# A change to a kernel

A Trainium2 kernel in raw Bass. Each change is traced through the code before it is run; then its result is given, and at the end why.

## The inputs

From the reference program:

~~~python
kernel_name = 'mk_xattn_ffn_d1_seqx_r2_4e2d91'
~~~

The reference program's inputs, by name, type and shape:

~~~text
x: float32 [8, 512, 2048]
ctx_4096: float32 [8, 512, 2048]
L0_xattn_Wt: float32 [512, 512]
L0_xattn_Wp: float32 [512, 512]
L0_xattn_Wg: float32 [512, 512]
L0_xattn_Wz: float32 [512, 64]
L0_xattn_gn_w: float32 [512]
L0_xattn_gn_b: float32 [512]
L0_ffn_up: float32 [16, 128, 512]
L0_ffn_down: float32 [16, 512, 128]
L0_ffn_perm: int32 [2048]
~~~

## The kernel

This version passes the check below. Parts that the changes do not touch are left out, as marked.

~~~python
from collections import Counter, defaultdict
from contextlib import ExitStack
import concourse.bass as bass
from concourse import mybir
F32 = mybir.dt.float32
F32R = mybir.dt.float32r
I32 = mybir.dt.int32
U32 = mybir.dt.uint32
ALU = mybir.AluOpType
ACT = mybir.ActivationFunctionType
AXIS = mybir.AxisListType
B = 8
C = 512
D = 2048
P = 128
NT = C // P
W = 512
NQ = D // W
ND = D // P
NM = 4
# ... lines 21 to 33 stand in the diff
S_LOAD = (-13, -10, -7, -2.8, -1, 3.2, 4.8, 6.8)
YHEADS = {1: (8, 9), 2: (4, 5, 6, 7)}
S_FIRST = ((-5.9, -4.9, -3.9, -2.9), (-9.9, -7.9, -5.9, -3.9))
S_LATE = {4: 2.55, 5: 2.8, 6: 3.3, 7: 4.4}
def units(i):
# ... lines 39 to 42 left out
    half = [8 * (i % 2) + h for h in range(8)]
    if i == 2:
        half = half[6:] + half[:6]
    ws = [(h, [i - 2, i - 1]) for h in half]
    if i == B - 1:
        rest = [8 * ((i + 1) % 2) + h for h in range(8)]
# ... lines 49 to 55 stand in the diff
        self.at = {}
    def up(self, signal, *key, sem=None, by=1):
        sem = sem or signal
        assert (signal, *key) not in self.at, (signal, key)
        self.n[sem] += by
        self.at[(signal, *key)] = (sem, self.n[sem])
        return (sem, self.n[sem])
    def dma(self, signal, *key, sem=None, count=1):
        return self.up(signal, *key, sem=sem, by=16 * count)
def plan():
    n = Counts()
    at, order, free, slot = n.at, [], {}, {}
# ... lines 68 to 70 left out
    def put(t, stage, *a):
        tasks.append((t, len(tasks), stage, a))
    def take(*buffers):
        return [t for k in buffers for t in held.pop(k, [])]
    def give(token, *buffers):
        for k in buffers:
            held[k].append(token)
    def ring(what, size):
        k = nxt[what] % size
        nxt[what] += 1
        return k
# ... lines 82 to 91 left out
    def load_s(i, j):
# ... lines 93 to 96 left out
        n.dma("s", i, j, sem=f"raw{k}", count=2)
# ... lines 98 to 115 left out
    def load_x(i, ct):
        free["x", i, ct] = take(("X", ct))
        n.dma("x", i, ct, sem=f"xin{ct}")
# ... lines 119 to 143 left out
    def y_lo(i, q):
# ... lines 145 to 166 left out
    def spread_sum(i):
        free["sb", i] = take(("FB", SBT))
        n.dma("sb", i, sem="sbt")
# ... lines 170 to 209 left out
    def load_wpl(i):
        u = parts(i)[1]
        free["wpll", i] = take(("R", u, 0), ("R", u, 1))
        n.dma("wpll", i)
        order.append(("load_wpl", i))
# ... lines 215 to 222 stand in the diff
            n.dma("wg", i, sem="wgl")
        order.append(("load_wg", i))
    def keep_wg():
        n.dma("wgk", count=2)
        order.append(("keep_wg",))
    def v_mm(i, ot):
        free["v", i, ot] = take(("PP", ot // 2, ot % 2))
        t = n.up("vmm", i, ot)
        if ot == blocks(i) - 1:
            u = parts(i)[1]
            give(t, ("HX",), ("R", 0, 0), ("R", 0, 1))
            give(t, *([("R", u, 0), ("R", u, 1)] if i else [("G", 0), ("G", 1)]))
        order.append(("v_mm", i, ot))
    def v_att(i, ot):
        if ot == 0:
            free["att", i] = take(("att",))
# ... lines 239 to 245 stand in the diff
        n.dma("ab", r, count=2)
        order.append(("load_ab", r))
    def ab_hi(r):
        free["abh", r] = take(("HX",))
# ... lines 250 to 257 left out
    def m_mm(r, e):
        free["mm", r, e] = take(*banks(2), *banks(3))
        t = n.up("mmm", r, e)
        if e:
            give(t, ("HX",), ("G", 0), ("G", 1))
        order.append(("m_mm", r, e))
    def m_ev(r, e, pr):
        free["mst", r, e, pr] = take(*[("FB", k) for k in STAGE[e, pr]])
# ... lines 266 to 310 stand in the diff
    def g_bank(i):
        return (3, 1) if i == 0 else (1, 1)
    def g_mean_mm(i):
        free["gm", i] = take(("PP", *g_bank(i)))
        give(n.up("gmm", i, 0), ("att",), *([("half",)] if i >= LOCAL else []))
# ... lines 316 to 320 left out
    def g_var_mm(i):
        n.up("gmm", i, 1)
        order.append(("g_var_mm", i))
    def g_var_a(i):
# ... lines 325 to 327 left out
    def g_root(i):
# ... lines 329 to 331 left out
    def g_var_b(i):
# ... lines 333 to 337 left out
    def mean_x1(i):
# ... lines 339 to 387 left out
    def xln2(i, ct, half=None):
# ... lines 389 to 412 left out
    def load_raw(h):
        sem = f"rh{h}" if h in YHEADS[1] + YHEADS[2] else f"rw{h % 2}"
# ... lines 415 to 444 left out
    def g_lo(f, b):
# ... lines 446 to 479 left out
    def scatter(f, b, h):
        k = slot["fb", f]
        give(n.dma("sc", f, sem=f"sc{k}"), ("FB", k))
# ... lines 483 to 499 left out
    def load_wp():
        k = slot["wp"] = ring("raw", NRAW)
        free["wp"] = take(("raw", k))
        n.dma("wp", sem=f"raw{k}")
# ... lines 504 to 514 left out
        for pr in range(2):
# ... lines 516 to 533 left out
    for pr in range(2):
        put(10.5 + 0.1 * pr, fold_hi, pr)
        put(10.7 + 0.1 * pr, fold_lo, pr)
    for k, h in enumerate((10, 11, 12, 13, 14, 15, 0, 1, 2, 3)):
        t = 17 + 1.8 * k
        put(t, load_raw, h)
# ... lines 540 to 546 stand in the diff
    kept = []
    for i in range(B):
        s0 = base[i]
        nb = blocks(i)
        local = i >= LOCAL
        y0, v0, f0 = s0 + 16, s0 + 32, s0 + 32 + nb
        first = i == 0
# ... lines 554 to 569 left out
        for q in range(NQ):
            for ct in range(NT):
                t = s0 + 6 + 2.1 * ct + 0.4 * q + (1.9 if ct == 3 else 0)
                t = 10.4 + 1.4 * ct + 0.22 * q if first else s0 + 11 + 2.1 * ct + 0.5 * q if i == 1 else t
                put(t, bn_x, i, ct, q)
        if first:
            for ct in range(NT):
                put(5.4 + 1.7 * ct, load_x, i, ct)
        put(y0 + 2.2 + late, aggr_x, i)
# ... lines 579 to 588 stand in the diff
                put(y0 - 1.5 + 2.4 * q + 0.5 * ct + 2 * late, add_c, i, q, ct)
        put(y0 + 5.8 + late, sum_c, i)
        put(y0 + 5.9 + late, store_sum, i)
        put(y0 + (7.1 if local else 7.6 + late), spread_sum, i)
        for c1 in range(NT):
# ... lines 594 to 617 stand in the diff
            for e in range(2):
                put(s0 + 8.4 + 1.2 * e, m_mm, r, e)
                for pr in range(2):
                    t = s0 + 8.8 + 1.2 * (e + pr * e) + 0.05 * pr
# ... lines 622 to 631 left out
        if i:
            put(s0 + 12.5 if i > LOCAL else y0 + 1, load_wph, i)
            put(y0 + 12.1, load_wpl, i)
        for ot in range(nb):
# ... lines 636 to 657 stand in the diff
        put(e + 0.9, shift_x1, i)
        put(e + 1.8, turn_sd, i)
        put(e + 1.9, store_sd, i)
        put(f0 + 43 if last else f0 + 29.5 if i == 0 else e + 5, spread_sd, i)
        for ct in range(NT):
            for half in range(2 if last else 0):
# ... lines 664 to 676 left out
        for g, (b, h, x) in enumerate(gs):
            lead = f0 + 2 * g
            tg = max(lead - 6.5, v0 - 1)
            if i == 1 and g < 3:
                tg = v0 - 3.6 + 0.1 * g
            elif g == 0:
                tg = y0 + 7.9 if i == 2 else v0 - 3
            elif 1 < i < B - 1 and g == 1:
# ... lines 685 to 691 stand in the diff
                left = 2 * end - kk
                tu = f0 + (kk - 1 if kk else -1)
                td = f0 + kk + 1.5
                if left < 3:
                    td = f0 + 2 * end + (-0.5 * left if last else (1.5, 0)[left - 1])
# ... lines 697 to 716 left out
    for t, _, stage, a in sorted(tasks, key=lambda t: t[:2]):
# ... lines 718 to 721 left out
class Passed:
    def __init__(self, engine, sems):
        self.engine, self.sems, self.seen = engine, sems, {}
    def wait_ge(self, sem, value):
        if self.seen.get(sem, 0) < value:
            self.seen[sem] = value
            self.engine.wait_ge(self.sems[sem], value)
# ... lines 729 to 731 left out
def build_in(nc, ctx, x, cx, xT, cT, Wt, WpT, Wg, WpS, WgS, WzT, gnw, gnb, up, down, perm, outs):
    def sb(name, shape, dt=F32):
        return ctx.enter_context(nc.sbuf_tensor(name, shape, dt))
    def f32(ap):
        return ap.bitcast(F32)
    order, at, free, slot, total = plan()
    S = {name: ctx.enter_context(nc.semaphore("s_" + name)) for name in total}
    PP = [ctx.enter_context(nc.psum_tensor(f"PP{k}", [P, 2, 512], F32)) for k in range(4)]
# ... lines 740 to 742 left out
    HX = sb("HX", [P, 4, 512], F32R)
    RAW = [sb(f"RAW{k}", [P, 4, 512]) for k in range(NRAW)]
# ... lines 745 to 748 left out
    FB = sb("FB", [P, NFB, 512])
    SMM = sb("SMM", [P, 4, 512])
    SM = [SMM[:, 2 * k:2 * k + 2, :].rearrange("p a n -> p (a n)").rearrange("p (r k c) -> p k r c", r=4, k=2)
# ... lines 752 to 760 stand in the diff
    gb = sb("gb", [P, NT])
    half = sb("half", [P, 2, NT])
# ... lines 763 to 770 left out
    rs = sb("rs", [P, 3, NT])
# ... lines 772 to 781 left out
    gm = sb("gm", [P, 2, NT])
    sm = sb("sm", [P, 6, NT])
# ... lines 784 to 790 stand in the diff
    vq_d = nc.dram_tensor("vq_scratch", [B, 4, 2, P], F32, kind="Internal")
    def cols(k):
# ... lines 793 to 798 left out
    def s_bank(c1):
        return PP[c1 // 2][:, c1 % 2, :]
# ... lines 801 to 805 left out
    def h_tile(f, p, lo):
        name, *k = slot["h", f, p]
        if name == "HX":
            return HX[:, 2 * lo:2 * lo + 2, :]
        return R[k[0]][:, 4 * k[1] + 2 * lo:4 * k[1] + 2 * lo + 2, :]
    def rows_of(f):
        return FB[:, slot["fb", f], :]
    def w_tile(w):
        return R[2][:, 4 * (w - 2):4 * (w - 2) + 4, :] if w in (2, 3) else WW[w % 2]
# ... lines 815 to 823 stand in the diff
        name, k = slot["tb", i, q][0]
        t = FB[:, 0:4, :] if name == "FB" else SMM[:] if name == "SM" else RAW[k][:]
# ... lines 826 to 832 left out
    def tensor(eng):
        pe = Passed(eng, S)
        for stage, *a in order:
# ... lines 836 to 904 left out
            elif stage == "g_mean_mm":
                i = a[0]
                for t in free["gm", i]:
                    pe.wait_ge(*t)
                pe.wait_ge(*at["avg", 3])
                pe.wait_ge(*at["mvy", i, NT])
# ... lines 911 to 919 stand in the diff
                pe.wait_ge(*at["gst", i, "sum"])
                eng.matmul(g_bank(i)[:, 8:12], avg[:], sm[:, 2, :], start=True, stop=True).then_inc(S["gmm"], 1)
# ... lines 922 to 927 left out
                g, wt, pp = G[f % 2], w_tile(w), PP[slot["up", f, p]]
# ... lines 929 to 952 left out
    def scalar(eng):
        act = Passed(eng, S)
        for stage, *a in order:
            if stage == "fold_hi":
                pr = a[0]
                act.wait_ge(*at["wc", pr])
                eng.copy(WC[:, 0, 2 * pr:2 * pr + 2, :], PP[2 + pr][:]).then_inc(S["wch"], 1)
            elif stage == "ab_hi":
                r = a[0]
                act.wait_ge(*at["ab", r])
                for t in free["abh", r]:
                    act.wait_ge(*t)
                eng.copy(HX[:], FB[:, 2:6, :]).then_inc(S["abh"], 1)
            elif stage == "m_ev":
# ... lines 967 to 971 left out
                eng.copy(FB[:, k:k + 2, :], PP[2 + pr][:]).then_inc(S["mev"], 1)
            elif stage == "wp_hi":
                act.wait_ge(*at["wp",])
                eng.copy(HX[:], RAW[slot["wp"]][:]).then_inc(S["wph"], 1)
# ... lines 976 to 981 left out
            elif stage == "y_hi":
# ... lines 983 to 986 left out
                eng.copy(R[slot["y", i, q]][:, 0:4, :], RAW[slot["c", i, q]][:]).then_inc(S["yhi"], 1)
            elif stage == "row_c":
# ... lines 989 to 995 left out
                eng.activation(FB[:, CJ, :], RAW[slot["c", i, q]][:, ct, :], ACT.Identity, scale=1.0,
                               accum_out=sxc[:, ct, q:q + 1]).then_inc(S["cs"], 1)
            elif stage == "y_ev":
# ... lines 999 to 1002 left out
                eng.copy(Z[:, 2 * pr:2 * pr + 2, cols(q)], PP[2 + pr][:]).then_inc(S["yev"], 1)
            elif stage == "s_evh":
                i, c1 = a
                act.wait_ge(*at["sfix", i, c1])
                act.wait_ge(*at["rs1", i])
                if c1 == 0:
                    for t in free["sev", i]:
# ... lines 1010 to 1030 stand in the diff
                cs = slice(hf * 1024, (hf + 1) * 1024)
                act.wait_ge(*at["nm1", i, 1])
                act.wait_ge(*at["x1", i, ct, hf])
# ... lines 1034 to 1042 left out
                eng.activation(junk, Z[:, ct, cs], ACT.Square, bias=nm1[:, 1, ct:ct + 1], scale=1.0,
                               accum_out=sq[:, ct, hf:hf + 1]).then_inc(S["sq"], 1)
            elif stage == "xln2":
                i, ct, half = a
# ... lines 1047 to 1050 left out
                eng.activation(Z[:, ct, cs], Z[:, ct, cs], ACT.Identity, bias=nm2[:, ct:ct + 1],
                               scale=rs[:, 1, ct:ct + 1]).then_inc(S["xln2"], 1)
# ... lines 1053 to 1066 left out
    def vector(eng):
        dve = Passed(eng, S)
        for stage, *a in order:
            if stage == "constants":
                eng.memset(half[:, 0, :], -0.5).then_inc(S["half"], 1)
                eng.memset(half[:, 1, :], 0.5).then_inc(S["half"], 1)
# ... lines 1073 to 1076 left out
                eng.memset(every[:], 1.0 / 64).then_inc(S["avg"], 1)
# ... lines 1078 to 1080 left out
            elif stage == "ab_lo":
# ... lines 1082 to 1085 left out
                eng.tensor_tensor(HX[64:128, 0:2, :], FB[64:128, 2:4, :], f32(HX[64:128, 0:2, :]),
                                  ALU.subtract).then_inc(S["abl"], 1)
                eng.tensor_tensor(GG[:, 2:4, :], FB[:, 4:6, :], f32(HX[:, 2:4, :]),
                                  ALU.subtract).then_inc(S["abl"], 1)
# ... lines 1090 to 1110 stand in the diff
                dve.wait_ge(*at["wch", pr])
                eng.tensor_tensor(WC[:, 1, 2 * pr:2 * pr + 2, :], PP[2 + pr][:],
                                  f32(WC[:, 0, 2 * pr:2 * pr + 2, :]), ALU.subtract).then_inc(S["wcl"], 1)
# ... lines 1114 to 1117 left out
            elif stage == "aggr_x":
# ... lines 1119 to 1127 left out
                eng.tensor_scalar(nmu[:], mv1[:, :, 0], -1.0, None, ALU.mult).then_inc(S["nmu"], 1)
# ... lines 1129 to 1139 left out
            elif stage == "add_c" and a[0] == 0:
# ... lines 1141 to 1143 left out
                eng.tensor_tensor(X[:, ct, cols(q)], X[:, ct, cols(q)], RAW[slot["c", i, q]][:, ct, :],
                                  ALU.add).then_inc(S["xc"], 1)
            elif stage == "sum_c":
# ... lines 1147 to 1154 left out
                eng.tensor_reduce(colc[:, 0:NT], sxc[:], AXIS.X, ALU.add).then_inc(S["sst"], 1)
# ... lines 1156 to 1159 left out
                eng.scalar_tensor_tensor(out=scol[:], in0=mv1[:, :, 0], scalar=float(D), in1=colc[:, 0:NT],
                                         op0=ALU.mult, op1=ALU.add).then_inc(S["sst"], 1)
            elif stage == "s_fix":
# ... lines 1163 to 1166 left out
                bank = s_bank(c1)
                eng.scalar_tensor_tensor(out=bank, in0=FB[:, SBT, :],
                                         scalar=nmu[:, c1:c1 + 1], in1=bank, op0=ALU.mult,
                                         op1=ALU.add).then_inc(S["sfix"], 1)
# ... lines 1171 to 1178 stand in the diff
            elif stage == "bn_y":
                i, q, ot = a
                dve.wait_ge(*at["yev", i, q, ot // 2])
# ... lines 1182 to 1193 left out
            elif stage == "v_att":
                i, ot = a
                dve.wait_ge(*at["vmm", i, ot])
                dve.wait_ge(*at["wg", i])
# ... lines 1198 to 1201 left out
                eng.tensor_tensor_reduce(out=bank, in0=bank, in1=wg_tile(i, ot), scale=1.0,
                                         scalar=0.0, op0=ALU.mult, op1=ALU.add,
                                         accum_out=am[:, 0, ot:ot + 1]).then_inc(S["att"], 1)
            elif stage == "g_mean":
                i = a[0]
                gst = S["gst"]
                dve.wait_ge(*at["gmm", i, 0])
# ... lines 1209 to 1216 stand in the diff
                dve.wait_ge(*at["gst", i, "square"])
                eng.tensor_tensor(sm[:, 2, :], sm[:, 1, :], mvy[:, :, 1], ALU.add).then_inc(gst, 1)
                if i >= LOCAL:
                    dve.wait_ge(*at["gst", i, "high"])
                eng.tensor_scalar(sm[:, 3, :], gm[:, 0, :], 64.0, None, ALU.mult).then_inc(gst, 1)
            elif stage == "g_var_a":
                i = a[0]
                gst = S["gst"]
                dve.wait_ge(*at["gmm", i, 1])
                dve.wait_ge(*at["gst", i, "att"])
                eng.tensor_tensor(sm[:, 4, :], g_bank(i)[:, 8:12], sm[:, 3, :], ALU.mult).then_inc(gst, 1)
                dve.wait_ge(*at["gst", i, "va"])
                eng.tensor_tensor(sm[:, 4, :], sm[:, 4, :], sm[:, 3, :], ALU.mult).then_inc(gst, 1)
            elif stage == "g_var_b":
                i = a[0]
                gst = S["gst"]
                dve.wait_ge(*at["gpw", i, 1])
                eng.tensor_tensor(sm[:, 0, :], rs[:, 2, :], sm[:, 3, :], ALU.mult).then_inc(gst, 1)
                dve.wait_ge(*at["gst", i, "r"])
# ... lines 1236 to 1238 left out
                eng.tensor_tensor(sm[:, 5, :], sm[:, 0, :], gw[:], ALU.mult).then_inc(gst, 1)
                dve.wait_ge(*at["gst", i, "A"])
                eng.tensor_tensor(sm[:, 1, :], gm[:, 1, :], sm[:, 5, :], ALU.mult).then_inc(gst, 1)
                dve.wait_ge(*at["gst", i, "mA"])
# ... lines 1243 to 1245 left out
                eng.tensor_tensor(bc[:], gb[:], sm[:, 1, :], ALU.subtract).then_inc(gst, 1)
            elif stage == "mean_x1":
                i = a[0]
                dve.wait_ge(*at["gst", i, "A"])
                for t in free["nm1", i]:
                    dve.wait_ge(*t)
                eng.tensor_tensor(nm1[:, 0, :], sm[:, 5, :], mvy[:, :, 0], ALU.mult).then_inc(S["nm1"], 1)
                dve.wait_ge(*at["nm1", i, 0])
                eng.scalar_tensor_tensor(out=nm1[:, 1, :], in0=scol[:], scalar=-1.0 / D, in1=nm1[:, 0, :],
                                         op0=ALU.mult, op1=ALU.subtract).then_inc(S["nm1"], 1)
            elif stage == "x1_piece":
                i, ct, hf = a
                cs = slice(hf * 1024, (hf + 1) * 1024)
                dve.wait_ge(*at["gst", i, "A"])
                dve.wait_ge(*at["yev", i, NQ - 1, ct // 2])
                dve.wait_ge(*at["xc", i, NQ - 1, ct])
                eng.scalar_tensor_tensor(out=Z[:, ct, cs], in0=Z[:, ct, cs], scalar=sm[:, 5, ct:ct + 1],
                                         in1=X[:, ct, cs], op0=ALU.mult, op1=ALU.add).then_inc(S["x1"], 1)
            elif stage == "sum_sq":
# ... lines 1265 to 1268 left out
                eng.tensor_reduce(vr[:], sq[:], AXIS.X, ALU.add).then_inc(S["vr"], 1)
            elif stage == "shift_x1":
# ... lines 1271 to 1275 left out
                eng.tensor_tensor(nm2[:], nm1[:, 1, :], rs[:, 1, :], ALU.mult).then_inc(S["nm2"], 1)
# ... lines 1277 to 1279 left out
                dve.wait_ge(*at["gst", i, "bc"])
# ... lines 1281 to 1304 left out
                eng.tensor_tensor(h_tile(f, p, 1), PP[slot["up", f, p]][:], f32(h_tile(f, p, 0)),
                                  ALU.subtract).then_inc(S["hlo"], 1)
            elif stage == "add_r":
# ... lines 1308 to 1310 left out
                eng.tensor_tensor(rows_of(f), PP[1][:, f % 2, :], rows_of(f),
                                  ALU.add).then_inc(S["rr"], 1)
    def gpsimd(eng):
        pool = Passed(eng, S)
        for stage, *a in order:
            if stage == "wp_lo":
                pool.wait_ge(*at["wph",])
                eng.tensor_tensor(GG[:], RAW[slot["wp"]][:], f32(HX[:]), ALU.subtract).then_inc(S["wpl"], 1)
# ... lines 1319 to 1343 left out
            elif stage == "root_x":
                i = a[0]
                pool.wait_ge(*at["mv1", i, NT - 1])
                eng.tensor_scalar(ve[:, 0, :], mv1[:, :, 1], EPS, None, ALU.add).then_inc(S["ve1"], 1)
                pool.wait_ge(*at["ve1", i])
                pool.wait_ge(*at["half", 1])
                for t in free["rs1", i]:
                    pool.wait_ge(*t)
                eng.tensor_tensor(rs[:, 0, :], ve[:, 0, :], half[:, 0, :], ALU.pow).then_inc(S["rs1"], 1)
            elif stage == "root_x1":
                i = a[0]
                pool.wait_ge(*at["vr", i])
                eng.tensor_scalar(ve[:, 1, :], vr[:], 1.0 / D, EPS, ALU.mult, ALU.add).then_inc(S["rs2"], 1)
# ... lines 1357 to 1359 left out
                eng.tensor_tensor(rs[:, 1, :], ve[:, 1, :], half[:, 0, :], ALU.pow).then_inc(S["rs2"], 1)
# ... lines 1361 to 1363 left out
                eng.tensor_tensor(sd[:, 0, :], ve[:, 1, :], half[:, 1, :], ALU.pow).then_inc(S["rs2"], 1)
            elif stage == "g_root":
                i = a[0]
                pool.wait_ge(*at["gst", i, "vaa"])
                eng.tensor_scalar(ve[:, 2, :], sm[:, 4, :], EPS, None, ALU.add).then_inc(S["gpw"], 1)
                pool.wait_ge(*at["gpw", i, 0])
                eng.tensor_tensor(rs[:, 2, :], ve[:, 2, :], half[:, 0, :], ALU.pow).then_inc(S["gpw"], 1)
# ... lines 1371 to 1379 left out
            elif stage == "add_c" and a[0]:
                i, q, ct = a
                pool.wait_ge(*at["c", i, q])
                pool.wait_ge(*at["x", i, ct])
# ... lines 1384 to 1395 stand in the diff
                pool.wait_ge(*at["glo", f])
                pool.wait_ge(*at["sdmb", b])
                rows = rows_of(f).rearrange("p (r c) -> p r c", r=4)
                eng.tensor_tensor(rows, rows, SM[b % 2][:, 0],
                                  ALU.mult).then_inc(S["rmul"], 1)
                pool.wait_ge(*at["rmul", f])
                eng.tensor_tensor(rows, rows, SM[b % 2][:, 1],
                                  ALU.add).then_inc(S["radd"], 1)
# ... lines 1404 to 1408 left out
    def sync(eng):
        sp = Passed(eng, S)
        for stage, *a in order:
            if stage == "load_setup":
                eng.dma_start(Z[:, :, 0:C], Wt.rearrange("(t p) c -> p t c", p=P)).then_inc(S["wt"], 16)
                sp.wait_ge(*at["bd0",])
# ... lines 1415 to 1420 left out
            elif stage == "load_wp":
                for t in free["wp"]:
                    sp.wait_ge(*t)
                eng.dma_start(RAW[slot["wp"]][:], WpT.rearrange("(t p) o -> p t o", p=P)).then_inc(
                    S[f"raw{slot['wp']}"], 16)
            elif stage == "keep_wp":
                sp.wait_ge(*at["wph",])
                sp.wait_ge(*at["wpl",])
                eng.dma_start(wp_d[:, 0:4, :], f32(HX[:])).then_inc(S["wpk"], 16)
                eng.dma_start(wp_d[:, 4:8, :], f32(GG[:])).then_inc(S["wpk"], 16)
            elif stage == "load_s":
                i, j = a
                k = slot["s", i, j]
                for t in free["s", i, j]:
                    sp.wait_ge(*t)
                rows = slice(256 * j, 256 * (j + 1))
                if (i, j) == (0, 0):
                    for t, sem in enumerate((S["sfirst"], S[f"raw{k}"])):
                        for e, src in enumerate((xT, cT)):
                            eng.dma_start(RAW[k][:, 2 * e + t, :],
                                          src[i, rows, :].rearrange("(p t) c -> p t c", t=2)[:, t, :]).then_inc(sem, 16)
                    continue
                eng.dma_start(RAW[k][:, 0:2, :], xT[i, rows, :].rearrange("(p t) c -> p t c", t=2)).then_inc(
                    S[f"raw{k}"], 16)
                eng.dma_start(RAW[k][:, 2:4, :], cT[i, rows, :].rearrange("(p t) c -> p t c", t=2)).then_inc(
                    S[f"raw{k}"], 16)
            elif stage == "load_x":
                i, ct = a
                for t in free["x", i, ct]:
                    sp.wait_ge(*t)
                eng.dma_start(X[:, ct, :], x[i, part(ct), :]).then_inc(S[f"xin{ct}"], 16)
            elif stage == "load_c":
                i, q = a
                k = slot["c", i, q]
                for t in free["c", i, q]:
                    sp.wait_ge(*t)
                eng.dma_start(RAW[k][:], cx[i, :, cols(q)].rearrange("(t p) d -> p t d", p=P)).then_inc(
                    S[f"raw{k}"], 16)
            elif stage == "store_x":
                i, q = a
                sp.wait_ge(*at["tr", i, q, NT - 1])
                for r in range(4):
                    eng.dma_start(xg_rows(i, q, r), tb_part(i, q, r)).then_inc(S[f"xg{q}"], 16)
            elif stage == "load_wg":
# ... lines 1465 to 1471 stand in the diff
                    eng.dma_start(f32(HX[:, :, 256:512]), wg_d[:, :, :]).then_inc(S["wgl"], 16)
                    continue
# ... lines 1474 to 1503 stand in the diff
                sp.wait_ge(*at["wpk",])
                nc1 = blocks(a[0]) * P
                eng.dma_start(f32(HX[:, :, 0:nc1]), wp_d[:, 0:4, 0:nc1]).then_inc(S["wphl"], 16)
            elif stage == "load_wpl":
                for t in free["wpll", a[0]]:
                    sp.wait_ge(*t)
                sp.wait_ge(*at["wpk",])
                nc1 = blocks(a[0]) * P
                eng.dma_start(f32(wpl_unit(a[0])[:, 0:4, 0:nc1]), wp_d[:, 4:8, 0:nc1]).then_inc(S["wpll"], 16)
            elif stage == "load_w":
                w, h, j = a
                for t in free["w", w, j]:
                    sp.wait_ge(*t)
                sp.wait_ge(*at["wk", h])
                eng.dma_start(f32(w_tile(w)[:, 2 * j:2 * j + 2, :]), w_d[h, :, 2 * j:2 * j + 2, :]).then_inc(
                    S[f"w{w if w in (2, 3) else w % 2}{j}"], 16)
            elif stage == "store_sum":
                i = a[0]
                sp.wait_ge(*at["sst", i, "row"])
# ... lines 1523 to 1525 left out
            elif stage == "spread_sum":
                i = a[0]
                sp.wait_ge(*at["vs", i])
                for t in free["sb", i]:
                    sp.wait_ge(*t)
                eng.dma_start(FB[:, SBT, :], vs_d[i].partition_broadcast(P)).then_inc(S["sbt"], 16)
            elif stage == "store_sd":
                i = a[0]
                sp.wait_ge(*at["tsd", i])
# ... lines 1535 to 1537 left out
            elif stage == "spread_sd":
                i = a[0]
                sp.wait_ge(*at["vq", i])
                for t in free["sm", i]:
                    sp.wait_ge(*t)
# ... lines 1543 to 1555 left out
def kernel(x, ctx_4096, L0_xattn_Wt, L0_xattn_Wp, L0_xattn_Wg, L0_xattn_Wz, L0_xattn_gn_w, L0_xattn_gn_b,
# ... lines 1557 to 1563 left out
    ins = {
        "x": x, "cx": ctx_4096, "xT": np.asarray(x).transpose(0, 2, 1), "cT": np.asarray(ctx_4096).transpose(0, 2, 1),
        "Wt": L0_xattn_Wt, "WpT": np.asarray(L0_xattn_Wp).T, "Wg": L0_xattn_Wg,
        "WpS": twice(L0_xattn_Wp), "WgS": twice(L0_xattn_Wg),
        "WzT": np.asarray(L0_xattn_Wz).reshape(8, 64, 64).transpose(0, 2, 1),
# ... lines 1569 to 1575 stand in the diff
        arrays["in_" + name] = a
        args.append(nc.dram_tensor("in_" + name, a.shape, mybir.dt.from_np(a.dtype), kind="ExternalInput").ap())
    args.append([nc.dram_tensor(f"out_{b}", (2048, 512), F32, kind="ExternalOutput").ap() for b in range(8)])
# ... lines 1579 to 1583 left out
~~~

## The check

Each version is built for the chip and then run in the instruction-level simulator with its race detector on. The run must end, and the outputs must be finite and agree with the reference within bounds. A version can fail by a data race, a semaphore race, a deadlock, NaN or inf, wrong values, a read of memory that it has not written, or a refusal by the build. The simulator fills memory that was never written with NaN and refuses most reads of bytes that still belong to an earlier tile.

## Change 1, to the kernel above

~~~diff
--- before.py
+++ after.py
@@ -21,13 +21,11 @@
 EPS = 1e-5
 NRAW = 3
 NFB = 6
-TURN = [(15.9, 19.0, 22.3, 25.5)] + [(13.5, 17.7, 22.8, 30.65)] + [(13.5, 17.7, 22.2, 27.8)] * 5
+TURN = [(15.9, 19.0, 22.3, 25.5)] + [(13.5, 17.7, 22.8, 30.65)] + [(13.5, 17.7, 22.2, 27.8)] + [(13.5, 18.8, 22.6, 27.8)] * 4
 SBT = 5
 CJ = 4
 UPS = (0, 2, 3)
 LOCAL = 3
-GP = (0, 1)
-GD = (2, 3)
 STAGE = {(0, 0): (0, 1), (0, 1): (2, 3), (1, 0): (4, 5), (1, 1): (0, 1)}
 S_EARLY = ([(-1 + 0.2 * dt, 0.5 + 0.2 * dt) for dt in range(4)],
            [(2.0, 2.5), (2.25, 2.75), (3.0, 3.25), (3.5, 3.75)])
@@ -49,7 +47,9 @@
         ws = ws[:1] + [(h, [i - 1]) for h in rest] + ws[1:] + [(h, [i]) for h in range(ND)]
     return ws
 def blocks(i):
-    return NT - 2 if i >= LOCAL else NT
+    return NT - 2 if i > LOCAL else NT - 1 if i == LOCAL else NT
+def sums(i):
+    return range(2 if i == LOCAL else 0, 4)
 class Counts:
     def __init__(self):
         self.n = Counter()
@@ -215,8 +215,8 @@
     def load_wg(i):
         if i == 0:
             n.dma("wg", 0, sem="wg0")
-        elif i < LOCAL:
-            k = slot["wg", i] = slot["c", i, 3]
+        elif i <= LOCAL:
+            k = slot["wg", i] = slot["c", i, 3] if i < LOCAL else ring("raw", NRAW)
             free["wg", i] = take(("raw", k))
             n.dma("wg", i, sem=f"raw{k}")
         else:
@@ -239,7 +239,7 @@
         t = n.up("att", i, ot)
         give(t, ("PP", ot // 2, ot % 2))
         if ot == blocks(i) - 1:
-            give(t, *([("HX",)] if i >= LOCAL else [("raw", slot["wg", i])] if i else [("SM", 0), ("SM", 1)]))
+            give(t, *([("HX",)] if i > LOCAL else [("raw", slot["wg", i])] if i else [("SM", 0), ("SM", 1)]))
         order.append(("v_att", i, ot))
     def load_ab(r):
         free["ab", r] = take(*[("FB", k) for k in range(2, 6)])
@@ -266,45 +266,27 @@
         give(n.up("mev", r, e, pr), *banks(2 + pr))
         order.append(("m_ev", r, e, pr))
     def store_m(r, e, pr):
-        give(n.dma("mst", 2 * r + e, pr, sem=f"mst{e}{pr}"), *[("FB", k) for k in STAGE[e, pr]])
+        give(n.dma("mst", 2 * (1 - r) + e, pr, sem=f"mst{e}{pr}"), *[("FB", k) for k in STAGE[e, pr]])
         order.append(("store_m", r, e, pr))
-    def load_m(i, g):
-        k = slot["m", i, g] = ring("raw", NRAW)
-        free["m", i, g] = take(("raw", k))
-        n.dma("m", i, g, sem=f"raw{k}")
-        order.append(("load_m", i, g))
+    def m_tile(i, c1):
+        return c1 // 2 if i == LOCAL else c1
+    def load_m(i, j):
+        k = slot["m", i, j] = ring("raw", NRAW)
+        free["m", i, j] = take(("raw", k))
+        n.dma("m", i, j, sem=f"raw{k}")
+        order.append(("load_m", i, j))
     def s_dot(i, c1, g):
-        if (c1, g) == (0, GD[0]):
+        if (c1, g) == (0, sums(i)[0]):
             free["dot", i] = take(("dot",))
         t = n.up("dot", i, c1, g)
-        if g == GD[-1]:
+        if g == sums(i)[-1]:
             give(t, ("PP", c1 // 2, c1 % 2))
-        if c1 == NT - 1:
-            give(t, ("raw", slot["m", i, g]))
+            if c1 == NT - 1 or m_tile(i, c1) != m_tile(i, c1 + 1):
+                give(t, ("raw", slot["m", i, m_tile(i, c1)]))
         order.append(("s_dot", i, c1, g))
-    def sums_free(i):
-        if ("half", i) not in free:
-            free["half", i] = take(("half",))
-    def s_cp(i, c1):
-        if c1 == 0:
-            free["sf", i] = take(("SF",))
-        t = n.up("scp", i, c1)
-        give(t, ("PP", c1 // 2, c1 % 2))
-        if c1 == NT - 1:
-            give(t, ("rs1",))
-        order.append(("s_cp", i, c1))
-    def s_mul(i, g, c1):
-        t = n.up("smul", i, g, c1)
-        if (g, c1) == (GP[-1], NT - 1):
-            give(t, ("SF",))
-        order.append(("s_mul", i, g, c1))
-    def s_acc(i, g):
-        sums_free(i)
-        give(n.up("sacc", i, g), ("raw", slot["m", i, g]))
-        order.append(("s_acc", i, g))
     def dot_sum(i):
-        sums_free(i)
-        for g in GD:
+        free["half", i] = take(("half",))
+        for g in sums(i):
             t = n.up("dsum", i, g)
         give(t, ("dot",), ("rs1",))
         order.append(("dot_sum", i))
@@ -540,7 +522,7 @@
         put(t + 3.3, w_hi, h)
         put(t + 3.4, w_lo, h)
         put(t + 3.5, keep_w, h)
-    base = [0, 36, 88] + [156 + 66 * k for k in range(B - 3)]
+    base = [0, 36, 88, 156] + [223 + 66 * k for k in range(B - 4)]
     f = 0
     w = 0
     w_used = {}
@@ -579,10 +561,10 @@
         put(y0 + (2.3 + late if i else 8), root_x, i)
         for q, t in enumerate((s0 + 9, s0 + 11, s0 + 13, y0 + 1.5 + late)):
             put(t, load_c, i, q)
-        put(s0 + 12.6 if i > LOCAL else y0 + 1.1 if local else y0 + (12.4 if i else 4.2), load_wg, i)
+        put(s0 + 12.6 if i > LOCAL else y0 + (12.4 if 0 < i < 3 else 4.2), load_wg, i)
         for q, t in enumerate((y0 - 3, y0 + 0.4, y0 + 4.3, y0 + 8.3)):
             put(t, y_hi, i, q)
-            put(t + 0.2, y_lo, i, q)
+            put(y0 + 9.15 if i > LOCAL and q == 3 else t + 0.2, y_lo, i, q)
         for q, t in enumerate((y0 - 1, y0 + 1.2, y0 + 2.6, y0 + 4.6)):
             for ct in range(NT):
                 put(t + 0.25 * ct + late, row_c, i, q, ct)
@@ -594,24 +576,16 @@
             put(y0 + 10.0 + 0.55 * c1 if local else y0 + 11.3 + (0.6 if i < 2 else 0) + 0.6 * c1, s_fix, i, c1)
             put(y0 + 10.25 + 0.55 * c1 if local else y0 + 11.5 + (0.6 if i < 2 else 0) + 0.6 * c1, s_evh, i, c1)
             put(y0 + 10.9 + 0.55 * c1 if local else y0 + 12.2 + (0.6 if i < 2 else 0) + 0.6 * c1, s_evl, i, c1)
-            if local:
-                put(y0 + 10.3 + 0.55 * c1, s_cp, i, c1)
-                for g in GD:
-                    put(y0 + (13.0, 14.2, 15.3, 16.6)[c1] + 0.1 * (g - GD[0]), s_dot, i, c1, g)
-                put(y0 + 11.4 + 0.55 * c1, s_mul, i, GP[0], c1)
-                put(f0 + 0.3 + 0.7 * c1, s_mul, i, GP[1], c1)
+            for g in sums(i) if local else ():
+                put(y0 + ((13.0, 14.2, 15.3, 16.6) if i == LOCAL else (12.7, 14.2, 15.7, 17.15))[c1] + 0.1 * g, s_dot, i, c1, g)
         if local:
-            put(y0 + 17.2, dot_sum, i)
-            put(y0 + 14.6, s_acc, i, GP[0])
-            put(f0 + 3.4, s_acc, i, GP[1])
-            put(y0 + 4.4, load_m, i, GD[0])
-            put(y0 + 6.2, load_m, i, GP[0])
-            put(y0 + 9.0, load_m, i, GD[1])
-            put(y0 + 16.7, load_m, i, GP[1])
-        if i == 2:
-            put(s0 + 1, keep_wg)
-        if i in (LOCAL - 1, LOCAL):
-            r = i - (LOCAL - 1)
+            put(y0 + (17.2 if i == LOCAL else 17.7), dot_sum, i)
+            for j, t in enumerate((6.2, 9.0) if i == LOCAL else (4.4, 6.2, 9.3, 13.2)):
+                put(y0 + t, load_m, i, j)
+        if i == LOCAL:
+            put(f0 + 4, keep_wg)
+        if i in (LOCAL, LOCAL + 1):
+            r = i - LOCAL
             put(s0 + 1.2, load_ab, r)
             put(s0 + 4.0, ab_hi, r)
             put(s0 + 4.3, ab_lo, r)
@@ -636,22 +610,23 @@
             put(v0 + ot + (0.5 if i and ot == nb - 1 else 0), v_mm, i, ot)
             put(v0 + ot + ((1.4 if i else 0.5) if ot == nb - 1 else 0.95), v_att, i, ot)
         put(v0 + nb - 0.6, aggr_y, i)
-        gs0 = f0 + (3.9 if local else 0)
+        later = 0 < i < B - 1
+        gs0 = f0 + (3.9 if later else 0)
         put(gs0 + 1.2, g_mean_mm, i)
         put(gs0 + 1.25, g_mean, i)
-        put(gs0 + (2.5 if local else 2.3), g_var_mm, i)
-        put(gs0 + (2.55 if local else 2.35), g_var_a, i)
-        put(gs0 + (2.6 if local else 2.4), g_root, i)
-        put(gs0 + (3.4 if local else 3.9 if first else 5.25), g_var_b, i)
+        put(gs0 + (2.5 if later else 2.3), g_var_mm, i)
+        put(gs0 + (2.55 if later else 2.35), g_var_a, i)
+        put(gs0 + (2.6 if later else 2.4), g_root, i)
+        put(gs0 + (3.9 if first or later else 5.25), g_var_b, i)
         last = i == B - 1
         for k in range(8):
             ct, hf = k // 2, k % 2
-            t = f0 + 5 + 0.8 * k if first else f0 + 7.45 + 2 * k if last else base[i + 1] - 0.3 + 0.95 * k
+            t = f0 + 5 + 0.8 * k if first else f0 + 3.25 + 2 * (k + 2) if last else base[i + 1] - 0.3 + 0.95 * k
             put(t, x1_piece, i, ct, hf)
             put(t + (1.2 if last else 0.9), square_x1, i, ct, hf)
             if hf and not last:
                 put(t + 0.1, load_x, i + 1, ct)
-        put(gs0 + (3.45 if local else 4.1 if first else 5.26), mean_x1, i)
+        put(gs0 + (4.1 if first or later else 5.26), mean_x1, i)
         e = f0 + 12 if first else f0 + 22.8 if last else base[i + 1] + 8.6
         put(e, sum_sq, i)
         put(e + 0.1, root_x1, i)
@@ -685,7 +660,7 @@
                 tg = y0 + 13.3 if i == 2 else v0 - 2.2
             put(tg, gather, f, b, h, (g + (4 if i > 1 else 0)) % NFB)
             put(lead - (2.45 if g else 3.9 if i == 2 else 3.0), g_hi, f, b)
-            put(lead - (2.1 if g else 3.7 if i == 2 else 2.8), g_lo, f, b)
+            put(lead - (2.1 if g else 3.7 if i == 2 else 1.7 if i > LOCAL else 2.8), g_lo, f, b)
             put(lead - 2.05, resid, f, b)
             for p in range(2):
                 kk = 2 * g + p
@@ -752,9 +727,8 @@
           for k in range(2)]
     avg = sb("avg", [P, P])
     every = sb("every", [P, P])
-    SF = sb("SF", [P, NT, C])
-    dot = sb("dot", [P, len(GD), NT])
-    dotj = sb("dotj", [P, len(GD), NT])
+    dot = sb("dot", [P, 4, NT])
+    dotj = sb("dotj", [P, 4, NT])
     ag = sb("ag", [P, 4])
     perm_sb = sb("perm_sb", [P, ND], I32)
     gw = sb("gw", [P, NT])
@@ -784,7 +758,7 @@
     bc = sb("bc", [P, NT])
     xg_d = [nc.dram_tensor(f"xg_scratch{b}", [D, C], F32, kind="Internal") for b in range(B)]
     w_d = nc.dram_tensor("w_scratch", [ND, P, 4, 512], F32, kind="Internal")
-    m_d = nc.dram_tensor("m_scratch", [4, P, NT, C], F32, kind="Internal")
+    m_d = nc.dram_tensor("m_scratch", [NT, P, 4, C], F32, kind="Internal")
     wg_d = nc.dram_tensor("wg_scratch", [P, 4, 256], F32, kind="Internal")
     wp_d = nc.dram_tensor("wp_scratch", [P, 8, 512], F32, kind="Internal")
     vs_d = nc.dram_tensor("vs_scratch", [B, C], F32, kind="Internal")
@@ -815,9 +789,13 @@
     def wpl_unit(i):
         return R[2 if i % 2 else 1] if i else GG
     def wg_tile(i, ot):
-        if i >= LOCAL:
+        if i > LOCAL:
             return f32(HX[:, 2 * ot:2 * ot + 2, 256:512])
         return (RAW[slot["wg", i]] if i else SMM)[:, ot, :].rearrange("p (s o) -> p s o", s=2)
+    def m_part(i, c1, g):
+        if i == LOCAL:
+            return RAW[slot["m", i, c1 // 2]][:, 2 * (c1 % 2) + g - 2, :]
+        return RAW[slot["m", i, c1]][:, g, :]
     def g_bank(i):
         return PP[3][:, 1, :] if i == 0 else PP[1][:, 1, :]
     def tb_tile(i, q):
@@ -911,9 +889,9 @@
                 pe.wait_ge(*at["att", i, blocks(i) - 1])
                 t = eng.matmul(g_bank(i)[:, 0:8], avg[:], am[:].rearrange("p a b -> p (a b)"), start=True, stop=True)
                 if i >= LOCAL:
-                    pe.wait_ge(*at["dsum", i, GD[-1]])
-                    pe.wait_ge(*at["sacc", i, GP[-1]])
-                    t = eng.matmul(g_bank(i)[:, 12:16], every[:], ag[:], start=True, stop=True)
+                    pe.wait_ge(*at["dsum", i, sums(i)[-1]])
+                    g0 = sums(i)[0]
+                    t = eng.matmul(g_bank(i)[:, 12 + g0:16], every[:], ag[:, g0:4], start=True, stop=True)
                 t.then_inc(S["gmm"], 1)
             elif stage == "g_var_mm":
                 i = a[0]
@@ -1010,21 +988,6 @@
                         act.wait_ge(*t)
                 eng.activation(R[0][:, c1, :], s_bank(c1), ACT.Identity,
                                scale=rs[:, 0, c1:c1 + 1]).then_inc(S["sevh"], 1)
-            elif stage == "s_cp":
-                i, c1 = a
-                act.wait_ge(*at["sfix", i, c1])
-                act.wait_ge(*at["rs1", i])
-                if c1 == 0:
-                    for t in free["sf", i]:
-                        act.wait_ge(*t)
-                eng.activation(SF[:, c1, :], s_bank(c1), ACT.Identity, scale=rs[:, 0, c1:c1 + 1]).then_inc(S["scp"], 1)
-            elif stage == "s_acc":
-                i, g = a
-                act.wait_ge(*at["smul", i, g, NT - 1])
-                for t in free["half", i]:
-                    act.wait_ge(*t)
-                m = RAW[slot["m", i, g]][:].rearrange("p a n -> p (a n)")
-                eng.activation(m, m, ACT.Identity, scale=1.0, accum_out=ag[:, g:g + 1]).then_inc(S["sacc"], 1)
             elif stage == "square_x1":
                 i, ct, hf = a
                 k = 2 * ct + hf
@@ -1090,21 +1053,21 @@
             elif stage == "s_dot":
                 i, c1, g = a
                 dve.wait_ge(*at["sfix", i, c1])
-                dve.wait_ge(*at["m", i, g])
-                if (c1, g) == (0, GD[0]):
+                dve.wait_ge(*at["m", i, c1 // 2 if i == LOCAL else c1])
+                if (c1, g) == (0, sums(i)[0]):
                     for t in free["dot", i]:
                         dve.wait_ge(*t)
-                m, k = RAW[slot["m", i, g]][:, c1, :], g - GD[0]
+                m = m_part(i, c1, g)
                 eng.tensor_tensor_reduce(out=m, in0=s_bank(c1), in1=m, scale=1.0, scalar=0.0, op0=ALU.mult,
-                                         op1=ALU.add, accum_out=dot[:, k, c1:c1 + 1]).then_inc(S["dot"], 1)
+                                         op1=ALU.add, accum_out=dot[:, g, c1:c1 + 1]).then_inc(S["dot"], 1)
             elif stage == "dot_sum":
                 i = a[0]
-                dve.wait_ge(*at["dot", i, NT - 1, GD[-1]])
+                dve.wait_ge(*at["dot", i, NT - 1, sums(i)[-1]])
                 dve.wait_ge(*at["rs1", i])
                 for t in free["half", i]:
                     dve.wait_ge(*t)
-                for k, g in enumerate(GD):
-                    eng.tensor_tensor_reduce(out=dotj[:, k, :], in0=dot[:, k, :], in1=rs[:, 0, :], scale=1.0, scalar=0.0,
+                for g in sums(i):
+                    eng.tensor_tensor_reduce(out=dotj[:, g, :], in0=dot[:, g, :], in1=rs[:, 0, :], scale=1.0, scalar=0.0,
                                              op0=ALU.mult, op1=ALU.add, accum_out=ag[:, g:g + 1]).then_inc(S["dsum"], 1)
             elif stage == "fold_lo":
                 pr = a[0]
@@ -1171,8 +1134,6 @@
             elif stage == "s_evl":
                 i, c1 = a
                 dve.wait_ge(*at["sevh", i, c1])
-                if i >= LOCAL:
-                    dve.wait_ge(*at["scp", i, c1])
                 eng.scalar_tensor_tensor(out=R[0][:, 4 + c1, :], in0=s_bank(c1), scalar=rs[:, 0, c1:c1 + 1],
                                          in1=f32(R[0][:, c1, :]), op0=ALU.mult,
                                          op1=ALU.subtract).then_inc(S["sevl"], 1)
@@ -1209,8 +1170,9 @@
                 eng.tensor_copy(gm[:].rearrange("p a b -> p (a b)"), g_bank(i)[:, 0:8]).then_inc(gst, 1)
                 dve.wait_ge(*at["gst", i, "gm"])
                 if i >= LOCAL:
-                    eng.tensor_copy(gm[0:64, 0, 2:4], g_bank(i)[0:64, 12:16:2]).then_inc(gst, 1)
-                    eng.tensor_copy(gm[64:128, 0, 2:4], g_bank(i)[64:128, 13:16:2]).then_inc(gst, 1)
+                    g0 = sums(i)[0]
+                    eng.tensor_copy(gm[0:64, 0, 2 + g0 // 2:4], g_bank(i)[0:64, 12 + g0:16:2]).then_inc(gst, 1)
+                    eng.tensor_copy(gm[64:128, 0, 2 + g0 // 2:4], g_bank(i)[64:128, 13 + g0:16:2]).then_inc(gst, 1)
                 eng.tensor_tensor(sm[:, 0, :], am[:, 1, :], gm[:, 1, :], ALU.subtract).then_inc(gst, 1)
                 dve.wait_ge(*at["gst", i, "diff"])
                 eng.tensor_tensor(sm[:, 1, :], sm[:, 0, :], sm[:, 0, :], ALU.mult).then_inc(gst, 1)
@@ -1384,12 +1346,6 @@
                 pool.wait_ge(*at["bn1", i, ct, NQ - 1])
                 eng.tensor_tensor(X[:, ct, cols(q)], X[:, ct, cols(q)], RAW[slot["c", i, q]][:, ct, :],
                                   ALU.add).then_inc(S["xc"], 1)
-            elif stage == "s_mul":
-                i, g, c1 = a
-                pool.wait_ge(*at["m", i, g])
-                pool.wait_ge(*at["scp", i, c1])
-                m = RAW[slot["m", i, g]][:, c1, :]
-                eng.tensor_tensor(m, m, SF[:, c1, :], ALU.mult).then_inc(S["smul"], 1)
             elif stage == "resid":
                 f, b = a
                 pool.wait_ge(*at["ghi", f])
@@ -1465,7 +1421,7 @@
                 if a[0] == 0:
                     eng.dma_start(SMM[:], Wg.rearrange("(t p) o -> p t o", p=P)).then_inc(S["wg0"], 16)
                     continue
-                if a[0] >= LOCAL:
+                if a[0] > LOCAL:
                     sp.wait_ge(*at["wgk",])
                     for t in free["wphl", a[0]]:
                         sp.wait_ge(*t)
@@ -1474,30 +1430,38 @@
                 k = slot["wg", a[0]]
                 for t in free["wg", a[0]]:
                     sp.wait_ge(*t)
-                eng.dma_start(RAW[k][:], Wg.rearrange("(t p) o -> p t o", p=P)).then_inc(S[f"raw{k}"], 16)
+                nb = blocks(a[0])
+                eng.dma_start(RAW[k][:, 0:nb, :], Wg[0:nb * P, :].rearrange("(t p) o -> p t o", p=P)).then_inc(
+                    S[f"raw{k}"], 16)
             elif stage == "keep_wg":
                 for t in range(2):
                     eng.dma_start(wg_d[:, 2 * t:2 * t + 2, :],
                                   Wg[t * P:(t + 1) * P, :].rearrange("p (s o) -> p s o", s=2)).then_inc(S["wgk"], 16)
             elif stage == "load_ab":
                 r = a[0]
+                g = 2 * (1 - r)
                 for t in free["ab", r]:
                     sp.wait_ge(*t)
-                eng.dma_start(FB[:, 2:4, :], WpS[:, 2 * r:2 * r + 2, :]).then_inc(S["ab"], 16)
-                eng.dma_start(FB[:, 4:6, :], WgS[:, 2 * r:2 * r + 2, :]).then_inc(S["ab"], 16)
+                eng.dma_start(FB[:, 2:4, :], WpS[:, g:g + 2, :]).then_inc(S["ab"], 16)
+                eng.dma_start(FB[:, 4:6, :], WgS[:, g:g + 2, :]).then_inc(S["ab"], 16)
             elif stage == "store_m":
                 r, e, pr = a
                 sp.wait_ge(*at["mev", r, e, pr])
                 k = STAGE[e, pr][0]
-                eng.dma_start(m_d[2 * r + e, :, 2 * pr:2 * pr + 2, :], FB[:, k:k + 2, :]).then_inc(S[f"mst{e}{pr}"], 16)
+                eng.dma_start(m_d[2 * pr:2 * pr + 2, :, 2 * (1 - r) + e, :].rearrange("t p c -> p t c"),
+                              FB[:, k:k + 2, :]).then_inc(S[f"mst{e}{pr}"], 16)
             elif stage == "load_m":
-                i, g = a
-                k = slot["m", i, g]
-                for t in free["m", i, g]:
+                i, j = a
+                k = slot["m", i, j]
+                for t in free["m", i, j]:
                     sp.wait_ge(*t)
-                for pr in range(2):
-                    sp.wait_ge(*at["mst", g, pr])
-                eng.dma_start(RAW[k][:], m_d[g]).then_inc(S[f"raw{k}"], 16)
+                for g in sums(i):
+                    sp.wait_ge(*at["mst", g, j if i == LOCAL else j // 2])
+                if i == LOCAL:
+                    eng.dma_start(RAW[k][:].rearrange("p (t g) c -> p t g c", t=2),
+                                  m_d[2 * j:2 * j + 2, :, 2:4, :].rearrange("t p g c -> p t g c")).then_inc(S[f"raw{k}"], 16)
+                else:
+                    eng.dma_start(RAW[k][:], m_d[j]).then_inc(S[f"raw{k}"], 16)
             elif stage == "load_wph":
                 for t in free["wphl", a[0]]:
                     sp.wait_ge(*t)
@@ -1569,7 +1533,7 @@
         "gnw": np.asarray(L0_xattn_gn_w).reshape(4, 128).T, "gnb": np.asarray(L0_xattn_gn_b).reshape(4, 128).T,
         "up": L0_ffn_up, "down": L0_ffn_down, "perm": np.asarray(L0_ffn_perm).reshape(16, 128).T,
     }
-    nc = bacc.Bacc("TRN2", target_bir_lowering=False, num_devices=1, dynamic_dma_scratch_size=8192)
+    nc = bacc.Bacc("TRN2", target_bir_lowering=False, num_devices=1)
     arrays, args = {}, []
     for name, a in ins.items():
         a = np.ascontiguousarray(a)
~~~

### Trace

1. The hunks in order.
- TURN: entries 3 to 6 move 17.7 to 18.8 and 22.2 to 22.6; the list still has 7 entries. GP and GD go.
- `blocks`: 3 at i=3, 2 above. `sums(i)`: 2..3 at i=3, 0..3 above.
- `load_wg` plan and `v_att` give: i=3 moves from HX to a RAW ring slot.
- `store_m`, `load_m`, `s_dot`, `dot_sum`: g order reversed over r; m tiles go by c1. `s_cp`, `s_mul`, `s_acc` removed.
- base: 3 is 156, 4 is 223. Times for y_lo, s_dot, load_m, keep_wg, m_mm at i=3 and 4.
- `gs0` shift now for 0<i<7; x1_piece of the last; g_lo later for i>3.
- SBUF: SF gone, dot and dotj doubled, DMA scratch option dropped; in DRAM, m_d transposed.
- g_mean matmul and copies by g0; DMA forms for wg, ab, store_m, load_m.

2. Space. SF was [P,4,512] F32, 8192 bytes per partition. dot and dotj go from 2*4*4=32 to 64 bytes each, +64 in all. The scratch goes from 8192 to the default; the Trainium skill's SBUF page gives a 16 KiB scratch on trn2, thus +8192. Net +64 bytes. Many `sb` lines are left out, so the total cannot be formed. A small open risk remains.

3. Does m_d keep one meaning? Store r=0, e=0, pr=1 writes `m_d[2 * pr:2 * pr + 2, :, 2 * (1 - r) + e, :]`, that is tiles 2..3, g=2, from FB [P,2,512] as p t c. Inputs are `WpS[:, g:g + 2, :]` with g=2, so r=0 makes sums 2,3 and r=1 makes 0,1. At i=3, j=1 loads tiles 2..3, g 2:4, into RAW index 2t+(g-2); `m_part` for c1=3, g=3 reads 2*1+1=3, which is that row. At i=4, c1=2, g=1 reads RAW[:,1] of `m_d[2]`. Both agree, and shapes match: [P,2,2,512] on both sides.

4. Are stores landed before loads? i=3, j=0 waits mst(2,0) and mst(3,0): semaphores mst00 and mst10 at 16; j=1 does mst01 and mst11. i=4 waits g=0..3, so 32 on each needed semaphore. Could the r=1 store meet the 16 wait? Both are issued on SP, and SP has passed all four 16-waits in block 3 (by y0+9.0, 181) before the r=1 stores of block 4 (after 223+8.8). No semaphore ambiguity.

5. RAW ring of three, for i=3: c0..c3 take a, a+1, a+2, a. wg at y0+4.2 takes a+1; c1's users end by y0+2.4. m0 at 6.2 takes a+2; c2's y_lo is 4.5 and its add_c 4.8 (if `late` is 0 there; its definition is left out). m1 at 9.0 takes a; c3's y_lo is 8.5. All given earlier. For i>3: m0 a+1 at 4.4, m1 a+2 at 6.2, m2 a at 9.3, after y_lo q=3 at 9.15. m3 reuses a+1 at 13.2; s_dot(0,3) gives m0 at 12.7+0.3=13.0. That is the tightest one and it holds. The slots for tb are left out; the turn moved past 22.2 would change this only if it draws from the ring.

6. s_dot. The give at the last g: i=3, c1=0, m_tile 0 equals m_tile of 1, no give; c1=1 gives m0; c1=3 gives m1. For i>3 every c1 gives its own tile. Emission waits `at["m", i, c1 // 2 if i == LOCAL else c1]`, the same tile. PSUM: ACT's s_evh reads bank c1, but s_evl c1 (at most 12.55) precedes s_dot (12.7 or 13.2) on DVE and waits sevh. So no ACT/DVE collision, and the dropped scp wait had only guarded the removed reader.

7. Removed tokens. s_cp gave rs1 and s_acc took half. `dot_sum` now takes half itself and gives rs1; it follows s_evl on DVE, which waited sevh, so ACT's read of rs is covered. SF has no printed user left. smul, scp and sacc have no printed wait left.

8. PSUM at v. i=3 uses banks 0,1 of PP0 and bank 0 of PP1. v_mm ot=2 at y0+18.5 takes PP1 bank 0, given by s_dot(2,3) at 15.6. v_att(2) at y0+19.4 returns it; the first down is at f0+1.5=y0+20.5. Is wg present for ot=2? `RAW[k][:, 0:nb, :]` with nb=3 fills rows 0..2, `v_att` waits wg, and HX columns 0:384 plus wpl 0:384 are loaded by `nc1`.

9. g_mean at i=3: matmul writes columns 14:16 from ag[:,2:4], both written by dot_sum. Copies: gm[0:64,0,3:4] from 14:16:2, gm[64:128,0,3:4] from 15:16:2; one column each, ot=3. Column 2 comes from am, filled by v_att(2). For i=4, g0=0 restores 2:4. am columns not written this round hold earlier finite values and are overwritten in gm. `start=True` twice in the bank clears only bits; nothing accumulates.

10. gs0 shift and bank PP1,1. Downs use f%2. By the printed units, i=2..6 bring 16 each and i=7 brings 40 of 128, leaving 8 before i=2; so every block starts at even f. Bank 1 then serves g=1 at f0+3.5 and 4.5, and g=3 from 7.5. g_mean_mm at f0+5.1 and g_var_a at 6.45 fit between, now for i=1,2 also. add_r's time is left out, but blocks 3 to 6 had this spacing before. For i=7, f0+1.2 to 2.35 ends before 3.5, after s_dot(3,3) at f0-0.55. x1_piece at f0+7.25 follows g_var_b at f0+5.25.

11. Moving m_mm to i=3 and 4. f0+32 equals the next base in both: 124+32=156, 191+32=223. load_ab at s0+1.2 takes FB 2..5; the late gathers g=14,15 sit in slots 0 and 1, g=12,13 in 4 and 5, whose last down is near s0-3.5. HX goes m_mm e=1 (s0+9.6), then load_wph at s0+12.5. keep_wg at f0+4 of block 3 precedes load_wg of i=4, which waits wgk.

12. g_lo at lead-1.7 now follows resid (lead-2.05) in plan order, while resid waits glo. A cycle needs DVE, before glo, to wait, directly or through another engine, on a Pool stage after that resid. Between y0+15.95 and 16.3 the printed DVE work is s_dot and v_att, waiting on sfix, m, vmm and wg, none from Pool. The up at f0-1 still follows g_lo. No cycle shows.

13. Weighing. No printed line gives a fault. The riskiest new access is the m3 load into m0's slot, closed by `give(t, ("raw", slot["m", i, m_tile(i, c1)]))` at 13.0 and the `free["m", i, j]` waits. What remains is the +64 bytes and hidden tb slots. The forecast is that the version passes; a race or a refusal for space would come next.

Verdict before the run: it passes the check (chance of passing: 80 in 100).

### Result

The version passed the check.

## Why change 1 passed

A near version failed with a data race:

~~~text
RaceCondition: Single-core race (core 0)
WRITE(RAW0) without proper synchronization with prior op READ(RAW0) which is DVE instruction #747, but this WRITE is only synchronized with DVE instructions through #744. The current op is SDMA packets on HWDGE queue of SP (qSPDynamicHW) engines 0,1,2,3,4,5,6,7,8,9,10,11,12,13,14,15 (#316 on engine 0).
Prior Instruction I-13865 : DVE TensorTensor wait:S[s_yhi]>=20 out=[dt.float32r@R2_set+2048:[[4096, 128], [1, 2048]]] in=[dt.float32@RAW0_set:[[2048, 128], [1, 2048]], dt.float32@R2_set:[[4096, 128], [1, 2048]]] op=AluOpType.subtract  update:S[s_ylo]++1
[cut]
~~~

From that version to this one:

~~~diff
--- before.py
+++ after.py
@@ -581,5 +581,5 @@
         if local:
             put(y0 + (17.2 if i == LOCAL else 17.7), dot_sum, i)
-            for j, t in enumerate((6.2, 9.0) if i == LOCAL else (4.4, 6.2, 9.0, 13.2)):
+            for j, t in enumerate((6.2, 9.0) if i == LOCAL else (4.4, 6.2, 9.3, 13.2)):
                 put(y0 + t, load_m, i, j)
         if i == LOCAL:
~~~

The place most easily broken is the third M load of a batch past `LOCAL`. Counting the three-slot ring, c0 to c3 take a, a+1, a+2, a and the M tiles a+1, a+2, a, a+1, so tile 2 lands where c3 was.

Stages are planned in order of their time, and `free["m", i, j] = take(("raw", k))` collects only tokens already given. The change moves the q=3 `y_lo` from 8.5 to `y0 + 9.15 if i > LOCAL and q == 3`. This version plans the load at 9.3, so the wait includes that read.

The near version planned it at 9.0. Its message names a SP DMA write of RAW0, synchronised with DVE only through #744, against a DVE subtract reading RAW0 at #747. That subtract waits for `s_yhi` at 20: four per batch, hence batch 4, q=3. Only 9.0 to 9.3 differs. The `give` inside `y_lo` is left out, but the message agrees with it.

In the kernel before change 1, the load at 9.0 followed `y_lo` at 8.5.

The deciding rule comes from the code: a token given after the `take` does not guard that load.

On a chip. No chip run of this version is shown, and a pass in the simulator leaves that open.

The trace in hindsight. The forecast was right. Step 5 decided it: "m2 a at 9.3, after y_lo q=3 at 9.15". The same step is false in "That is the tightest one": m3 follows its last reader by 13.2 - 13.0 = 0.2, m2 by 9.3 - 9.15 = 0.15, and step 13 repeats the choice of m3.

Step 12 is false in "the printed DVE work is s_dot and v_att": for i>3 the first v_att is at v0 + 0.95 = y0 + 16.95, outside 15.95 to 16.3. Step 11 is false for i=3 in "then load_wph at s0+12.5": `put(s0 + 12.5 if i > LOCAL else y0 + 1, load_wph, i)` puts it at y0 + 1 = s0 + 17 there, still after m_mm e=1.

Steps 2, 5 and 10 leaned on left-out lines (SBUF total, tb slots, `add_r`). The pass settles the space doubt for the build, and the slot and order doubts in the simulator only.

To carry over. Where a planner collects buffer tokens in order of stage times, delaying a reader requires checking that every later load into its ring slot is still planned after it. Compare the gaps for each load, not only the one that looks new.
